# A change to a kernel

A Trainium2 kernel in raw Bass. Each change is traced through the code before it is run; then its result is given, and at the end why.

## The inputs

From the reference program:

~~~python
kernel_name = 'mk_decoder_postln_d1_seqx_r4_b5c017'
~~~

The reference program's inputs, by name, type and shape:

~~~text
x: float32 [16, 256, 512]
ctx_512: float32 [16, 256, 128]
L0_attn_Wq: float32 [512, 512]
L0_attn_bq: float32 [512]
L0_attn_Wk: float32 [512, 512]
L0_attn_bk: float32 [512]
L0_attn_Wv: float32 [512, 512]
L0_attn_bv: float32 [512]
L0_attn_Wo: float32 [512, 512]
L0_attn_bo: float32 [512]
L0_ffn_w_gate: float32 [2048, 512]
L0_ffn_w_up: float32 [2048, 512]
L0_ffn_w_down: float32 [512, 2048]
~~~

## The kernel

This version passes the check below. Parts that the changes do not touch are left out, as marked.

~~~python
from contextlib import ExitStack
import concourse.bass as bass
from concourse import mybir
ALU = mybir.AluOpType
ACT = mybir.ActivationFunctionType
F32 = mybir.dt.float32
BF16 = mybir.dt.bfloat16
FP8 = mybir.dt.float8e4
AX_X = mybir.AxisListType.X
P = 128
EPS = 1e-5
MAGIC = 1.5 * 2.0 ** 23
class Signal:
    def __init__(self, sem, per_batch, unit=1, credit=0):
        self.sem, self.per_batch, self.unit, self.credit = sem, per_batch, unit, credit
    def value(self, n, k):
        return n * (self.per_batch * self.unit) + (k + self.credit) * self.unit
def after(eng, signal, n, k=None):
    v = signal.value(n, signal.per_batch if k is None else k)
    if v > 0:
        eng.wait_ge(signal.sem, v)
def decoder_layer(nc, x, ctx, wq, bq, wk, bk, wv, bv, wo, bo, w_gate, w_up, w_down, hadamard, identity, out):
    B, L, D = x.shape
    T, DK = ctx.shape[1:]
    F = w_gate.shape[0]
    DC, FC = D // P, F // P
    LT, TT = L // P, T // P
    HD = 16
    NH, NG = D // HD, DK // HD
    GQ = NH // NG
    LIN_SCALE = float(32) ** -0.5
    SLOT = 1024
# ... lines 33 to 42 stand in the diff
            return stack.enter_context(nc.sbuf_tensor(name, shape, dt))
        def sem(name):
            return stack.enter_context(nc.semaphore(name))
        def signal(name, per_batch, unit=1, credit=0):
            return Signal(sem(name), per_batch, unit, credit)
        psum = stack.enter_context(nc.psum_tensor("psum", [P, 4, SLOT], F32))
        ident = sb("ident", [P, P])
        ident16 = sb("ident16", [P, P], BF16)
        had = sb("had", [P, P])
        magic = sb("magic", [P, 1])
# ... lines 53 to 59 stand in the diff
        gateT = sb("gateT", [P, DC, F], FP8)
        upT = sb("upT", [P, DC, F], FP8)
        downT = sb("downT", [P, FC, D], FP8)
        absum = sb("absum", [P, 16])
        abtot = sb("abtot", [P, 3])
        wscale = sb("wscale", [P, 3])
        wthr = sb("wthr", [P, 3])
        wnthr = sb("wnthr", [P, 3])
        x_in = sb("x_in", [P, LT, D])
        y1 = sb("y1", [P, 2, LT, D])
        c_in = sb("c_in", [P, TT, DK])
        work = sb("work", [P, 4, DC * L])
        xT, phiq = (work[:, i, :].rearrange("p (c l) -> p c l", c=DC) for i in (0, 3))
        elu, kv = (work[:, i, :].rearrange("p (t d) -> p t d", t=LT) for i in (1, 2))
        qp = [work[:, 1, 0:512].bitcast(BF16).rearrange("p (c l) -> p c l", c=DC),
              work[:, 1, 512:1024].bitcast(BF16).rearrange("p (c l) -> p c l", c=DC),
              work[:, 3, 0:512].bitcast(BF16).rearrange("p (c l) -> p c l", c=DC)]
# ... lines 77 to 89 stand in the diff
        attn_mem = sb("attn_mem", [P, 8192])
        qst = attn_mem[:, 0:4096].bitcast(BF16).rearrange("p (h l) -> p h l", h=NH)
        prob = attn_mem[:, 4096:8192].rearrange("p (g t s) -> p g t s", g=2, t=TT)
        mneg = sb("mneg", [P, 2, LT, NH // 2])
        mp = sb("mp", [NH // 2, 2, 2, L], BF16)
        rden = sb("rden", [P, LT, NH // 2])
        r2 = sb("r2", [P, LT, D])
        y2 = sb("y2", [P, LT, D])
        gstats = sb("gstats", [P, LT, 6])
        gmv = sb("gmv", [P, LT, 2])
        gvare = sb("gvare", [P, LT])
        grstd = sb("grstd", [P, LT])
        fstats = sb("fstats", [P, LT, 6])
        fmv = sb("fmv", [P, LT, 2])
# ... lines 104 to 121 left out
        r3 = sb("r3", [P, LT, D])
        ones = r3[:, 0, 0:P]
        q_dram = nc.dram_tensor("q_dram", (2, 3, D, L), BF16, kind="Internal").ap()
# ... lines 125 to 127 left out
        orders = {
            "sp": """c_store.0-3 t_load.2-2 t_load.0-1 x_fetch x_split-1 x_stack.0-1 c_store.1-3 x_stack.1-1 s_mT.0-1 t_load.1-1
                s_mT.1-1""",
            "pe": """s_pv.7-3/1 x_load-1/0 s_out.1-3/2 t_sum.2-3/1 x_split-2/3 t_quarter.1.3-3/2 t_quarter.2.0-3/2 x_k.0-1/1
                t_quarter.2.1-3/0 t_quarter.2.2-3/2 t_quarter.2.3-3/0 t_sum.0-2/0 x_k.1-1 x_kst.0-2/3 d_hT-3/0 d_hx-3/2
                x_v.0-1/0 x_v.1-1 d_qx-3/1 s_max.0-2/2 s_max.1-2/3 t_quarter.0.0-2/1 s_max.2-2/0 c_gate.0-3/1 s_max.3-2/2
# ... lines 134 to 165 left out
        def unit_of(name, args):
# ... lines 167 to 174 left out
            return {"x_load": "xT", "x_c": "S", "x_split": "y1T", "d_hT": "hT", "d_hx": "hx", "d_qx": "qxT"}.get(name)
        steps_of, slot_of, fills = {}, {}, []
        for engine, text in orders.items():
# ... lines 178 to 196 left out
        reader = {}
        owner = {}
        def region(u):
            return psum[:, place[u][0], :]
        def fill_begins(pe, u, n):
            slot = place[u][0]
            if slot in owner:
                batch, v = owner[slot]
                after(pe, reader[v][0], batch, reader[v][1])
            owner[slot] = (n, u)
        def fill_ends(mm, u):
            mm.then_inc(filled[chain[u], place[u][0]].sem, 1)
        def unit_filled(eng, u, n):
            slot, k = place[u]
            after(eng, filled[chain[u], slot], n, k + 1)
        consts_in = sem("consts_in")
        consts_set = sem("consts_set")
        bias_step = sem("bias_step")
        bias_set = sem("bias_set")
        raw_in = [sem(f"raw_in{m}") for m in range(4)]
        ff_in = [signal(f"ff_in{m}", 1, 16) for m in range(3)]
        sums_step = signal("sums_step", 6)
        scale_made = signal("scale_made", 6)
        lower_made = [signal(f"lower_made{k}", 6) for k in range(2)]
        tern_made = signal("tern_made", 12)
        square_filled = sem("square_filled")
        square_read = {"act": sem("square_read_act"), "dve": sem("square_read_dve")}
        wscale_made = signal("wscale_made", 3)
        weights_made = signal("weights_made", 12)
# ... lines 226 to 233 stand in the diff
        kv_made = signal("kv_made", 1)
        phiq_made = signal("phiq_made", 1)
# ... lines 236 to 241 stand in the diff
        q2_made = signal("q2_made", 1)
        q_out = [signal(f"q{i}_out", 1, 16) for i in range(3)]
        q_stacked = [signal(f"q_stacked{h}", 6, 16) for h in range(2)]
        neg_max = signal("neg_max", 16)
        m0_made = [signal(f"m0_made{h}", 1) for h in range(2)]
        m1_made = [signal(f"m1_made{h}", 1) for h in range(2)]
        m_stacked = [signal(f"m_stacked{h}", 2, 16) for h in range(2)]
        exp_made = signal("exp_made", 2 * NG)
        OT_made = signal("OT_made", NG)
        norm_step = [signal(f"norm_step{h}", 2) for h in range(2)]
        r2_made = signal("r2_made", 2)
        ln2 = signal("ln2", 5)
        rstd2 = signal("rstd2", 1)
# ... lines 255 to 263 left out
        d_made = signal("d_made", 4)
        fly = [signal(f"fly{t}", 8) for t in range(LT)]
        dT_made = signal("dT_made", 4)
        hd_made = signal("hd_made", 4)
        dscale = signal("dscale", 10)
        hd_round = signal("hd_round", 4)
        qd_made = signal("qd_made", 4)
        qdT_made = signal("qdT_made", 2)
        ln3 = signal("ln3", 8)
        rstd3 = signal("rstd3", 2)
        y3_made = signal("y3_made", 2)
        stored = [signal(f"stored{t}", 1, 16) for t in range(LT)]
        reader.update({"xT": (xT_made, 1), "K": (phik_made, 1), "V": (kv_made, 1), "Q": (phiq_made, 1),
# ... lines 277 to 283 stand in the diff
        reader.update({f"scores{u}": (exp_made, u + 1) for u in range(2 * NG)})
        reader.update({f"pv{g}": (OT_made, g + 1) for g in range(NG)})
        reader.update({f"gate{j}": (sil_made, j + 1) for j in range(4)})
        reader.update({f"up{j}": (d_made, j + 1) for j in range(4)})
        reader.update({f"dT{t}{'ab'[k]}": (dT_made, 2 * t + k + 1) for t in range(LT) for k in range(2)})
        reader.update({f"H{t}{'ab'[k]}": (hd_made, 2 * t + k + 1) for t in range(LT) for k in range(2)})
        reader.update({f"q{t}": (qdT_made, t + 1) for t in range(LT)})
        reader.update({f"dn{t}": (ln3, 4 * t + 1) for t in range(LT)})
        block = stack.enter_context(nc.Block())
        def all_batches(engine, w):
            steps = w.steps()
            for i in range(-LEAD, B + LEAD):
                for off, name, args in steps_of[engine]:
# ... lines 297 to 300 left out
        def _(sp):
            for m, w in enumerate((wq, wk, wv, wo)):
                sp.dma_start(raw_sq[m], w.rearrange("(t p) d -> p t d", p=P)).then_inc(raw_in[m], 16)
                if m == 0:
                    sp.dma_start(ident[:, :], identity).then_inc(consts_in, 16)
                    sp.dma_start(had[:, :], hadamard).then_inc(consts_in, 16)
                    for j, b in enumerate((bk, bv, bq, bo)):
                        sp.dma_start(braw[3 * j:3 * j + 3], b.rearrange("(o d) -> o d", o=1).broadcast_to([3, D]))\
# ... lines 309 to 317 left out
            class Sync:
# ... lines 319 to 326 left out
                def x_fetch(self, n):
# ... lines 328 to 330 left out
                    after(sp, k_parts, n - 1)
                    after(sp, v_made, n - 1)
                    load_context(n)
                def x_stack(self, n, h):
                    after(sp, exp_made, n - 1, 8 * (h + 1))
                    for part, blocks in enumerate(((0, 3, 5), (1, 4), (2,))):
                        after(sp, q_out[part], n)
                        for b in blocks:
                            sp.dma_start(qst[b * HD:(b + 1) * HD, 16 * h:16 * h + 16, :],
                                         q_dram[n % 2, part, 256 * h:256 * h + 256].rearrange("(h d) l -> d h l", d=HD))\
                                .then_inc(q_stacked[h].sem, 16)
                def x_split(self, n):
                    after(sp, q_stacked[0], n - 2)
                    after(sp, q_stacked[1], n - 2)
# ... lines 345 to 348 left out
                def s_mT(self, n, h):
                    after(sp, m0_made[h], n)
                    sp.dma_start(qst[KR:KR + 1, 16 * h:16 * h + 16, :], mp[:, h, 0, :]).then_inc(m_stacked[h].sem, 16)
                    after(sp, m1_made[h], n)
                    sp.dma_start(qst[KR + 1:KR + 2, 16 * h:16 * h + 16, :], mp[:, h, 1, :])\
                        .then_inc(m_stacked[h].sem, 16)
                def c_store(self, n, t):
                    after(sp, y3_made, n, t + 1)
                    sp.dma_start(out[n].rearrange("(t p) d -> p t d", p=P)[:, t, :], r3[:, t, :])\
                        .then_inc(stored[t].sem, 16)
            all_batches("sp", Sync())
            for t in range(LT):
                after(sp, stored[t], B - 1)
# ... lines 362 to 367 stand in the diff
                m, k = divmod(i, 2)
                if i >= 4:
                    pe.wait_ge(square_read[("act", "dve")[i % 2]], i // 2 - 1)
                pe.wait_ge(raw_in[m], 16)
                for dc in range(DC):
                    for e in range(2):
                        last = tr(psum[:, i % 4, (2 * dc + e) * P:(2 * dc + e + 1) * P],
                                  raw_sq[m][:, 2 * k + e, dc * P:(dc + 1) * P], ident[:, :])
                last.then_inc(square_filled, 1)
            for who in ("act", "dve"):
                pe.wait_ge(square_read[who], 4)
            class Tensor:
                def steps(self):
# ... lines 381 to 387 left out
                def t_sum(self, n, m):
# ... lines 389 to 391 left out
                    fill_ends(mm(region(u)[:, 0:1], ones, abtot[:, m:m + 1], start=True, stop=True), u)
                def t_quarter(self, n, m, k):
                    u = f"quarter{m}{k}"
                    fill_begins(pe, u, n)
                    pe.wait_ge(tern_made.sem, 4 * m + k + 1)
                    o = region(u).bitcast(BF16).rearrange("p (a b t) -> p a b t", a=4, b=4)
                    src = tern[k % 2].rearrange("p (b a t) -> p a b t", a=4, b=4)
                    for a in range(4):
                        for b in range(4):
                            last = tr(o[:, a, b, :], src[:, a, b, :], ident16[:, :])
                    fill_ends(last, u)
                def x_kst(self, n, h):
                    u = f"kst{h}"
                    fill_begins(pe, u, n)
                    after(pe, k_parts, n)
# ... lines 407 to 413 stand in the diff
                    after(pe, x_loaded, n)
                    o = region("xT").rearrange("p (c l) -> p c l", c=DC)
                    for c in range(DC):
                        for t in range(LT):
                            last = tr(o[:, c, t * P:(t + 1) * P], x_in[:, t, c * P:(c + 1) * P], ident[:, :])
                    fill_ends(last, "xT")
                def key_or_value(self, n, u, w, j, t):
# ... lines 421 to 427 stand in the diff
                        fill_ends(last, u)
                def x_k(self, n, t):
                    if t == 0:
                        after(pe, xT_made, n)
                        pe.wait_ge(bias_set, BIASES)
                    self.key_or_value(n, "K", "k", 0, t)
                def x_v(self, n, t):
                    if t == 0:
                        after(pe, xT_made, n)
                        pe.wait_ge(bias_set, BIASES)
                    self.key_or_value(n, "V", "v", 1, t)
                def x_q(self, n, e):
                    if e == 0:
                        after(pe, xT_made, n)
# ... lines 442 to 448 stand in the diff
                        fill_ends(last, "Q")
                def x_c(self, n):
                    fill_begins(pe, "S", n)
                    after(pe, kv_made, n)
                    for c in range(DC):
                        o = region("S")[:, c * L:(c + 1) * L]
                        mm(o, kv[:, 0, c * P:(c + 1) * P], upper[:, :], start=True, stop=False, skip_group_check=True)
                        last = mm(o[:, P:L], kv[:, 1, c * P:(c + 1) * P], upper[:, 0:P], start=False, stop=True,
                                  skip_group_check=True)
                    fill_ends(last, "S")
                def x_o(self, n, t):
                    if t == 0:
# ... lines 461 to 467 stand in the diff
                        fill_ends(last, "O")
                def x_split(self, n):
                    fill_begins(pe, "y1T", n)
                    after(pe, ln1, n)
                    o = region("y1T").rearrange("p (c l) -> p c l", c=DC)
                    for c in range(DC):
                        for t in range(LT):
# ... lines 475 to 488 stand in the diff
                    fill_begins(pe, u, n)
                    after(pe, neg_max, n, 8 * (h + 1))
                    for t in range(LT):
                        last = tr(region(u)[0:NH // 2, t * P:(t + 1) * P], mneg[:, h, t, :], ident[:, :])
                    fill_ends(last, u)
                def s_pv(self, n, g):
                    u = f"pv{g}"
                    fill_begins(pe, u, n)
                    if g == 0:
                        after(pe, v_made, n)
                    after(pe, exp_made, n, 2 * g + 2)
                    for t in range(TT):
                        for h in range(GQ):
                            last = mm(region(u)[32 * h:32 * h + 32, 0:L], vpad[:, t, g, :],
                                      prob[:, g % 2, t, h * L:(h + 1) * L], start=t == 0, stop=t == TT - 1,
                                      skip_group_check=True)
# ... lines 505 to 510 stand in the diff
                    fill_begins(pe, v, n)
                    for h in range(0, GQ, 2):
                        last = mm(region(v)[:, h * L:(h + 2) * L], kst[0:KM, g, t * P:(t + 1) * P],
                                  qst[0:KM, GQ * g + h:GQ * g + h + 2, :], start=True, stop=True)
                    fill_ends(last, v)
                def s_out(self, n, h):
                    u = f"out{h}"
                    fill_begins(pe, u, n)
                    after(pe, OT_made, n, 4 * (h + 1))
# ... lines 520 to 526 stand in the diff
                    after(pe, had4, n)
                    o = region("hT").rearrange("p (c l) -> p c l", c=DC)
                    for c in range(DC):
                        for t in range(LT):
                            last = tr(o[:, c, t * P:(t + 1) * P], hb2[:, t, c, :], ident[:, :])
                    fill_ends(last, "hT")
                def d_hx(self, n):
                    fill_begins(pe, "hx", n)
                    after(pe, hT_made, n)
                    for t in range(LT):
                        for c in range(DC):
                            last = mm(region("hx")[:, t * D + c * P:t * D + (c + 1) * P], hT[:, c, t * P:(t + 1) * P],
                                      had[:, :], start=True, stop=True)
                    fill_ends(last, "hx")
                def d_qx(self, n):
# ... lines 542 to 544 left out
                    for c in range(DC):
                        for t in range(LT):
                            last = tr(o[:, c, t * P:(t + 1) * P], qx[:, t, c * P:(c + 1) * P], ident16[:, :])
                    fill_ends(last, "qxT")
                def gate_or_up(self, n, u, w, j):
                    t, half = divmod(j, 2)
                    fill_begins(pe, u, n)
                    for k in range(2):
                        f0 = half * HALF + k * 512
                        for c in range(DC):
                            last = mm(region(u)[:, k * 512:(k + 1) * 512], qxT[:, c, t * P:(t + 1) * P],
# ... lines 556 to 565 left out
                def c_dT(self, n, t, k):
# ... lines 567 to 569 left out
                    for c in range(8):
                        last = tr(region(u)[:, c * P:(c + 1) * P], act_d[:, t, 8 * k + c, :], ident[:, :])
                    fill_ends(last, u)
                def c_H(self, n, t, k):
# ... lines 574 to 576 left out
                    for c in range(8):
                        last = mm(region(u)[:, c * P:(c + 1) * P], dT[:, 8 * k + c, :], had[:, :],
                                  start=True, stop=True)
                    fill_ends(last, u)
                def c_q(self, n, t):
                    u = f"q{t}"
                    fill_begins(pe, u, n)
                    for c in range(FC):
                        if c % 8 == 0:
                            after(pe, qd_made, n, 2 * t + c // 8 + 1)
                        last = tr(region(u).bitcast(BF16)[:, c * P:(c + 1) * P], qd[:, c * P:(c + 1) * P], ident16[:, :])
                    fill_ends(last, u)
                def c_dn(self, n, t):
# ... lines 590 to 592 left out
                    for c in range(FC):
                        last = mm(region(u)[:, 0:D], qdT[:, c, :], downT[:, c, :], start=c == 0, stop=c == FC - 1)
# ... lines 595 to 604 left out
        def square_copies(eng, who, copy):
            for i in range(("act", "dve").index(who), 8, 2):
                m, k = divmod(i, 2)
                eng.wait_ge(square_filled, i + 1)
                copy(wT["qkvo"[m]][:, :, 2 * k * P:(2 * k + 2) * P],
                     psum[:, i % 4, :].rearrange("p (c e) -> p c e", c=DC)).then_inc(square_read[who], 1)
        @block.scalar
        def _(act):
            def copy(dst, src):
                return nc.scalar.activation(dst, src, ACT.Copy)
# ... lines 615 to 617 left out
            act.wait_ge(consts_set, CONSTS)
            square_copies(act, "act", copy)
            class Scalar:
                def steps(self):
                    return {"t_quarter": self.t_quarter, "x_kst": self.x_kst, "x_load": self.x_load,
                            "x_k": self.x_k, "x_q": self.x_q, "x_split": self.x_split, "x_q1": self.x_q1,
                            "s_mT": self.s_mT, "s_scores": self.s_scores, "d_hT": self.d_hT, "d_hx": self.d_hx,
                            "d_round": self.d_round, "d_qx": self.d_qx, "c_gate": self.c_gate, "c_dT": self.c_dT,
                            "c_H": self.c_H, "c_round": self.c_round, "c_q": self.c_q}
                def t_quarter(self, n, m, k):
                    unit_filled(act, f"quarter{m}{k}", n)
                    src = region(f"quarter{m}{k}").bitcast(BF16).rearrange("p (a f) -> p a f", a=4)
                    dst = downT[:, 4 * k:4 * k + 4, :] if m == 2 else (gateT, upT)[m][:, :, 512 * k:512 * (k + 1)]
                    nc.scalar.activation(dst, src, ACT.Copy, saturate=False).then_inc(weights_made.sem, 1)
                def x_kst(self, n, h):
                    u = f"kst{h}"
                    after(act, exp_made, n - 1, 8 * (h + 1))
                    unit_filled(act, u, n)
# ... lines 636 to 641 stand in the diff
                def x_k(self, n, t):
                    after(act, q_out[0], n - 1)
                    after(act, q_out[1], n - 1)
                    after(act, q2_made, n - 1)
                    unit_filled(act, "K", n)
                    exp(work[:, 1, :], region("K"), bias=neg_one[:, 0:1]).then_inc(elu_made.sem, 1)
                def x_q(self, n, e):
                    after(act, phik_made, n)
                    unit_filled(act, "Q", n)
# ... lines 651 to 656 stand in the diff
                    copy(qp[1], qres).then_inc(q1_made.sem, 1)
                def s_mT(self, n, h):
                    unit_filled(act, f"mT{h}", n)
                    copy(mp[:, h, 0, :], region(f"mT{h}")[0:NH // 2, 0:L]).then_inc(m0_made[h].sem, 1)
                def s_scores(self, n, u):
                    g, t = divmod(u, TT)
                    if t == 0 and g >= 2:
                        unit_filled(act, f"pv{g - 2}", n)
                    unit_filled(act, f"scores{u}", n)
                    exp(prob[:, g % 2, t, :], region(f"scores{u}"), scale=1.0 / HD ** 0.5).then_inc(exp_made.sem, 1)
                def d_hT(self, n):
                    unit_filled(act, "hT", n)
                    copy(hT, region("hT").rearrange("p (c l) -> p c l", c=DC)).then_inc(hT_made.sem, 1)
                def d_hx(self, n):
                    unit_filled(act, "hx", n)
                    copy(hx, region("hx").rearrange("p (l d) -> p l d", l=LT)).then_inc(hx_made.sem, 1)
                def d_round(self, n):
                    after(act, xscale, n, 4)
                    for t in range(LT):
                        nc.scalar.activation(hx[:, t, :], hx[:, t, :], ACT.Identity, bias=magic[:, 0:1],
                                             scale=sc[:, 3, t:t + 1]).then_inc(hx_round.sem, 1)
                def d_qx(self, n):
                    unit_filled(act, "qxT", n)
                    copy(qxT, region("qxT").bitcast(BF16)[:, 0:1024].rearrange("p (c l) -> p c l", c=DC))\
                        .then_inc(qxT_made.sem, 1)
                def c_gate(self, n, j):
# ... lines 683 to 686 left out
                    unit_filled(act, f"gate{j}", n)
                    nc.scalar.activation(sil[:, j % 2, :], region(f"gate{j}"), ACT.Silu,
                                         scale=sc[:, 4, j // 2:j // 2 + 1]).then_inc(sil_made.sem, 1)
                def c_dT(self, n, t, k):
                    u = f"dT{t}{'ab'[k]}"
                    after(act, d_made, n)
                    unit_filled(act, u, n)
                    copy(dT[:, 8 * k:8 * k + 8, :], region(u).rearrange("p (c t) -> p c t", c=8))\
                        .then_inc(dT_made.sem, 1)
                def c_H(self, n, t, k):
# ... lines 697 to 699 left out
                    unit_filled(act, u, n)
                    copy(act_e[:, 8 * k:8 * k + 8, :], region(u).rearrange("p (c t) -> p c t", c=8))\
                        .then_inc(hd_made.sem, 1)
                def c_round(self, n, t):
                    after(act, dscale, n, 5 * t + 4)
                    for k in range(2):
                        e = act_e[:, 8 * k:8 * k + 8, :].rearrange("p c t -> p (c t)")
                        nc.scalar.activation(e, e, ACT.Identity, bias=magic[:, 0:1],
                                             scale=ds[:, 3, t:t + 1]).then_inc(hd_round.sem, 1)
                def c_q(self, n, t):
                    u = f"q{t}"
                    unit_filled(act, u, n)
                    copy(qdT[:, :, :].rearrange("p c t -> p (c t)"), region(u).bitcast(BF16)).then_inc(qdT_made.sem, 1)
            all_batches("act", Scalar())
        @block.vector
        def _(dve):
            nc.vector.memset(magic[:, :], MAGIC).then_inc(consts_set, 1)
# ... lines 717 to 727 stand in the diff
            nc.vector.tensor_tensor_scan(upper[:, 0:P], ident[:, :], ident[:, :], 0.0, ALU.add, ALU.bypass)\
                .then_inc(bias_set, 1)
            nc.vector.tensor_reduce(bmask[:, 0, :], ident[0:12, 0:12].rearrange("p (m k) -> p m k", m=NB), AX_X, ALU.add)\
                .then_inc(bias_step, 1)
            nc.vector.tensor_reduce(bmask[:, 1, 0:3], ident[0:12, 0:12].rearrange("p (m k) -> p k m", m=NB), AX_X, ALU.add)\
                .then_inc(bias_step, 1)
            dve.wait_ge(bias_step, 4)
            for m in range(NB):
                nc.vector.tensor_scalar(bsel[0:12, m, :], bsel[0:12, m, :], bmask[:, 0, m:m + 1], None, ALU.add)\
                    .then_inc(bias_set, 1)
            nc.vector.tensor_scalar(braw, braw, bmask[:, 0, 0:1], bmask[:, 0, 2:3], ALU.add, ALU.add)\
                .then_inc(bias_step, 1)
            dve.wait_ge(bias_step, 5)
            nc.vector.tensor_copy(bpart[0], braw).then_inc(bias_step, 1)
# ... lines 742 to 747 left out
            nc.vector.tensor_scalar(brow[0:12, :], bpart[0], bmask[:, 1, 0:1], None, ALU.mult).then_inc(bias_step, 1)
            dve.wait_ge(bias_step, 10)
            nc.vector.scalar_tensor_tensor(out=brow[0:12, :], in0=bpart[1], scalar=bmask[:, 1, 1:2], in1=brow[0:12, :],
                                           op0=ALU.mult, op1=ALU.add).then_inc(bias_step, 1)
            dve.wait_ge(bias_step, 11)
            nc.vector.scalar_tensor_tensor(out=brow[0:12, :], in0=bpart[2], scalar=bmask[:, 1, 2:3], in1=brow[0:12, :],
                                           op0=ALU.mult, op1=ALU.add).then_inc(bias_set, 1)
            square_copies(dve, "dve", nc.vector.tensor_copy)
            def statistics(n, signal_, first, r, st, m_v, ve, tiles):
# ... lines 757 to 766 left out
                nc.vector.tensor_scalar(ve[:, a:b], m_v[:, a:b, 1], EPS, None, ALU.add).then_inc(signal_.sem, 1)
            class Vector:
# ... lines 769 to 776 left out
                def t_abs(self, n, m):
                    dve.wait_ge(ff_in[m].sem, 16)
                    nc.vector.tensor_reduce(absum[:, :], ffn_mem[:, :].rearrange("p (a b) -> p a b", a=16), AX_X,
                                            ALU.add, apply_absolute_value=True).then_inc(sums_step.sem, 1)
                    dve.wait_ge(sums_step.sem, 2 * m + 1)
                    nc.vector.tensor_reduce(abtot[:, m:m + 1], absum[:, :], AX_X, ALU.add).then_inc(sums_step.sem, 1)
                def t_sum(self, n, m):
                    unit_filled(dve, f"sum{m}", n)
                    nc.vector.tensor_scalar(wscale[:, m:m + 1], region(f"sum{m}")[:, 0:1], 1.0 / (F * D), EPS,
# ... lines 786 to 797 left out
                def t_quarter(self, n, m, k):
                    i = 4 * m + k
                    dve.wait_ge(lower_made[k % 2].sem, i // 2 + 1)
                    if i >= 2:
                        m_, k_ = divmod(i - 2, 4)
                        unit_filled(dve, f"quarter{m_}{k_}", n)
# ... lines 804 to 810 left out
                def x_v(self, n, t):
                    unit_filled(dve, "V", n)
# ... lines 813 to 820 left out
                def x_ctx(self, n):
                    unit_filled(dve, "S", n)
                    after(dve, phiq_made, n)
                    nc.vector.scalar_tensor_tensor(out=work[:, 3, :], in0=work[:, 3, :], scalar=LIN_SCALE,
                                                   in1=region("S"), op0=ALU.mult, op1=ALU.mult)\
                        .then_inc(ctx_made.sem, 1)
                def x_o(self, n, t):
                    unit_filled(dve, "O", n)
                    after(dve, q0_made, n - 2)
                    nc.vector.tensor_tensor(y1[:, n % 2].rearrange("p l d -> p (l d)"), region("O"),
                                            x_in[:, :, :].rearrange("p l d -> p (l d)"), ALU.add).then_inc(ln1.sem, 1)
                    after(dve, ln1, n, 1)
                    statistics(n, ln1, 1, y1[:, n % 2], stats, mv, vare, (0, 1))
                def x_norm(self, n):
                    after(dve, rstd1, n)
                    for t in range(LT):
# ... lines 837 to 842 stand in the diff
                                            ALU.subtract).then_inc(qres_made.sem, 1)
                def x_q2(self, n):
# ... lines 845 to 853 stand in the diff
                    after(dve, m0_made[h], n)
                    nc.vector.tensor_tensor(mp[:, h, 1, :], region(f"mT{h}")[0:NH // 2, 0:L], mp[:, h, 0, :],
# ... lines 856 to 873 stand in the diff
                    statistics(n, ln2, 0, r2, fstats, fmv, fvare, (0, 1))
                def d_norm(self, n):
                    after(dve, rstd2, n)
                    for t in range(LT):
                        nc.vector.tensor_scalar(y2[:, t, :], r2[:, t, :], fmv[:, t, 0:1], frstd[:, t:t + 1],
                                                ALU.subtract, ALU.mult).then_inc(y2_made.sem, 1)
                def scales(self, n, sig, k, s, src, size, dequant):
                    root = float(size) ** -0.5
                    nc.vector.tensor_reduce(s[0], src, AX_X, ALU.max, apply_absolute_value=True).then_inc(sig.sem, 1)
                    after(dve, sig, n, k + 1)
                    nc.vector.tensor_scalar(s[1], s[0], root, EPS, ALU.mult, ALU.max).then_inc(sig.sem, 1)
                    after(dve, sig, n, k + 2)
                    nc.vector.reciprocal(s[2], s[1]).then_inc(sig.sem, 1)
# ... lines 887 to 891 left out
                def d_had(self, n):
# ... lines 893 to 896 left out
                    for j, op in enumerate((ALU.add, ALU.subtract)):
# ... lines 898 to 901 left out
                    for j, op in enumerate((ALU.add, ALU.subtract)):
                        nc.vector.tensor_tensor(b[:, :, j, :], a[:, :, 0, :], a[:, :, 1, :], op).then_inc(had4.sem, 1)
                def d_hx(self, n):
                    after(dve, hx_made, n)
                    self.scales(n, xscale, 0, [sc[:, j, :] for j in range(6)], hx, D, (0, 1))
                def c_up(self, n, j):
                    t, half = divmod(j, 2)
                    unit_filled(dve, f"up{j}", n)
# ... lines 910 to 917 left out
                def c_fly(self, n, t, s):
# ... lines 919 to 925 left out
                    for j, op in enumerate((ALU.add, ALU.subtract)):
# ... lines 927 to 940 left out
                def c_dn(self, n, t):
                    unit_filled(dve, f"dn{t}", n)
                    after(dve, stored[t], n - 1)
                    nc.vector.scalar_tensor_tensor(out=r3[:, t, :], in0=region(f"dn{t}")[:, 0:D], scalar=ds[:, 4, t:t + 1],
                                                   in1=y2[:, t, :], op0=ALU.mult, op1=ALU.add).then_inc(ln3.sem, 1)
# ... lines 946 to 953 left out
        def _(pool):
            def copy(dst, src):
                return nc.gpsimd.tensor_scalar(dst, src, 1.0, None, ALU.mult)
            def inverse_root(dst, src, sig):
                nc.gpsimd.tensor_tensor(dst, src, neg_half[:, 0:dst.shape[1]], ALU.pow).then_inc(sig.sem, 1)
            pool.wait_ge(consts_set, CONSTS)
            pool.wait_ge(consts_in, 16 * 6)
            class Pool:
# ... lines 962 to 972 left out
                def x_prep(self, n):
                    after(pool, c_loaded, n)
                    after(pool, kst_made[0], n - 1)
                    after(pool, kst_made[1], n - 1)
                    c = c_in[:, :, :].rearrange("p t (g o d) -> p (t g) o d", o=1, d=HD)
                    k = kst_in[:, :, :, :].rearrange("p t g r -> p (t g) r")
                    copy(k[:, :, 0:48].rearrange("p m (b d) -> p m b d", b=3),
                         c.broadcast_to([P, TT * NG, 3, HD])).then_inc(k_parts.sem, 1)
                    after(pool, k_parts, n, 1)
                    nc.gpsimd.tensor_tensor(kres[:, :, :], c[:, :, 0, :], k[:, :, 0:16], ALU.subtract)\
                        .then_inc(k_parts.sem, 1)
                    after(pool, k_parts, n, 2)
                    copy(k[:, :, 48:80].rearrange("p m (b d) -> p m b d", b=2),
                         kres[:, :, :].rearrange("p m (o d) -> p m o d", o=1)
                         .broadcast_to([P, TT * NG, 2, HD])).then_inc(k_parts.sem, 1)
# ... lines 988 to 993 stand in the diff
                    copy(vpad[:, :, :, 0:HD].rearrange("p t g d -> p (t g) d"),
                         c_in[:, :, :].rearrange("p t (g d) -> p (t g) d", d=HD)).then_inc(v_made.sem, 1)
                def x_o(self, n, t):
                    after(pool, ln1, n, 6)
                    inverse_root(rstd[:, :], vare[:, :], rstd1)
                def d_ln(self, n):
                    after(pool, ln2, n, 5)
                    inverse_root(frstd[:, :], fvare[:, :], rstd2)
                def c_dn(self, n, t):
                    after(pool, ln3, n, 4 * t + 4)
                    inverse_root(grstd[:, t:t + 1], gvare[:, t:t + 1], rstd3)
            all_batches("pool", Pool())
_INS = ["x", "ctx_512", "L0_attn_Wq", "L0_attn_bq", "L0_attn_Wk", "L0_attn_bk", "L0_attn_Wv", "L0_attn_bv",
# ... lines 1007 to 1027 left out
~~~

## The check

Each version is built for the chip and then run in the instruction-level simulator with its race detector on. The run must end, and the outputs must be finite and agree with the reference within bounds. A version can fail by a data race, a semaphore race, a deadlock, NaN or inf, wrong values, a read of memory that it has not written, or a refusal by the build. The simulator fills memory that was never written with NaN and refuses most reads of bytes that still belong to an earlier tile. The race detector takes semaphore waits and drains, with what follows from them, as order. Queue order serves between TensorE's matmuls and transposes, except in the row-tile case below; on another engine it does not order a compute instruction's write after an earlier compute instruction's read, whatever the distance. It also counts as data races, when nothing orders them, two engines on one PSUM bank and 32-partition quadrant, reads included; two matmuls from different row tiles of one tiling mode into one bank and quadrant; and two Pool instructions in which different Q7 cores both read or both write the same 16 partitions, the cores being counted from each operand's start partition. A wait on an engine's compute instruction covers its earlier compute instructions. Most reads of SBUF or PSUM bytes last written under another tensor's name are refused, padding included.

## Change 1, to the kernel above

~~~diff
--- before.py
+++ after.py
@@ -33,10 +33,11 @@
     KR = 6 * HD
     KM = KR + 2
     HALF = F // 2
-    CONSTS = 8
+    CONSTS = 10
     LEAD = 4
     BIASES = 7
     NB = 4
+    NOT = 5
     assert (L, T, D, F, DK) == (256, 256, 512, 2048, 128)
     with ExitStack() as stack:
         def sb(name, shape, dt=F32):
@@ -53,7 +54,7 @@
         neg_half = sb("neg_half", [P, LT])
         wT = {m: sb(f"wT_{m}", [P, DC, D]) for m in "qkvo"}
         brow = sb("brow", [P, D], BF16)
-        bsel = sb("bsel", [P, NB, L], BF16)
+        bsel = sb("bsel", [P, NB, 1], BF16)
         upper = sb("upper", [P, L])
         neg_one = sb("neg_one", [P, 1])
         bmask = sb("bmask", [12, 2, NB])
@@ -77,13 +78,15 @@
         qres = work[:, 2, :].rearrange("p (c l) -> p c l", c=DC)
         braw, bres = (work[0:12, 0, D * i:D * (i + 1)] for i in range(2))
         bpart = [work[0:12, 1, 256 * i:256 * (i + 1)].bitcast(BF16) for i in range(3)]
-        OT = sb("OT", [P, NG, L])
-        att = sb("att", [P, LT, D // 2])
+        OT = sb("OT", [P, NOT, L])
+        yT = sb("yT", [P, DC, L])
+        k2 = sb("k2", [P, 2, 2, T])
+        even = sb("even", [P, 2])
         stats = sb("stats", [P, LT, 6])
         mv = sb("mv", [P, LT, 2])
         vare = sb("vare", [P, LT])
         rstd = sb("rstd", [P, LT])
-        kst_in = sb("kst_in", [P, TT, NG, 100], BF16)
+        kst_in = sb("kst_in", [P, TT, NG, 132], BF16)
         kres = sb("kres", [P, TT * NG, HD])
         vpad = sb("vpad", [P, TT, NG, 32])
         kst = sb("kst", [P, NG, T], BF16)
@@ -226,8 +229,8 @@
         x_loaded = signal("x_loaded", 1, 16)
         c_loaded = signal("c_loaded", 1, 16)
         v_made = signal("v_made", 1)
-        k_parts = signal("k_parts", 4)
-        kst_made = [signal(f"kst_made{h}", 1) for h in range(2)]
+        k_parts = signal("k_parts", 5)
+        kst_made = [signal(f"kst_made{h}", 3) for h in range(2)]
         xT_made = signal("xT_made", 1)
         elu_made = signal("elu_made", 2)
         phik_made = signal("phik_made", 1)
@@ -236,6 +239,7 @@
         ctx_made = signal("ctx_made", 1)
         ln1 = signal("ln1", 8)
         rstd1 = signal("rstd1", 1)
+        yT_made = signal("yT_made", 1)
         q0_made = signal("q0_made", 1)
         qres_made = signal("qres_made", 1)
         q1_made = signal("q1_made", 1)
@@ -277,7 +281,7 @@
                        "S": (ctx_made, 1), "O": (ln1, 1), "y1T": (qres_made, 1),
                        "hT": (hT_made, 1), "hx": (hx_made, 1), "qxT": (qxT_made, 1)})
         for h in range(2):
-            reader.update({f"kst{h}": (kst_made[h], 1), f"mT{h}": (m1_made[h], 1), f"out{h}": (norm_step[h], 2)})
+            reader.update({f"kst{h}": (kst_made[h], 3), f"mT{h}": (m1_made[h], 1), f"out{h}": (norm_step[h], 2)})
         reader.update({f"sum{m}": (wscale_made, m + 1) for m in range(3)})
         reader.update({f"quarter{m}{k}": (weights_made, 4 * m + k + 1) for m in range(3) for k in range(4)})
         reader.update({f"max{u}": (neg_max, u + 1) for u in range(16)})
@@ -362,6 +366,8 @@
         @block.tensor
         def _(pe):
             mm, tr = nc.tensor.matmul, nc.tensor.transpose
+            def bias_rows(j, width):
+                return bsel[:, j, :].broadcast_to([P, width])
             pe.wait_ge(consts_in, 16 * 6)
             pe.wait_ge(consts_set, CONSTS)
             for i in range(8):
@@ -407,7 +413,15 @@
                     o = region(u).bitcast(BF16)[:, 0:1024].rearrange("p (g t) -> p g t", g=4)
                     for g in range(4):
                         for t in range(TT):
-                            last = tr(o[0:KM, g, t * P:(t + 1) * P], kst_in[:, t, 4 * h + g, 0:KM], ident16[:, :])
+                            tr(o[0:KM, g, t * P:(t + 1) * P], kst_in[:, t, 4 * h + g, 0:KM], ident16[:, :])
+                    o = region(u)[:, 512:1024].rearrange("p (c t) -> p c t", c=2)
+                    for c in range(2):
+                        for t in range(TT):
+                            for k in (0, 48, 100):
+                                for i in range(4):
+                                    last = mm(o[32 * i:32 * i + 32, c, t * P:(t + 1) * P],
+                                              kst_in[:, t, 4 * h + 2 * c + i // 2, k:k + 32], ident16[:, :],
+                                              start=k == 0, stop=k == 100, skip_group_check=True)
                     fill_ends(last, u)
                 def x_load(self, n):
                     fill_begins(pe, "xT", n)
@@ -421,7 +435,7 @@
                     if t == 0:
                         fill_begins(pe, u, n)
                     o = region(u)[:, t * D:(t + 1) * D]
-                    mm(o, bsel[:, j, 0:P], brow[:, :], start=True, stop=False)
+                    mm(o, bias_rows(j, P), brow[:, :], start=True, stop=False)
                     for c in range(DC):
                         last = mm(o, xT[:, c, t * P:(t + 1) * P], wT[w][:, c, :], start=False, stop=c == DC - 1)
                     if t == LT - 1:
@@ -442,7 +456,7 @@
                         pe.wait_ge(bias_set, BIASES)
                         fill_begins(pe, "Q", n)
                     o = region("Q")[:, e * L:(e + 1) * L]
-                    mm(o, brow[:, e * P:(e + 1) * P], bsel[:, 2, :], start=True, stop=False)
+                    mm(o, brow[:, e * P:(e + 1) * P], bias_rows(2, L), start=True, stop=False)
                     for c in range(DC):
                         last = mm(o, wT["q"][:, c, e * P:(e + 1) * P], xT[:, c, :], start=False, stop=c == DC - 1)
                     if e == DC - 1:
@@ -461,7 +475,7 @@
                         fill_begins(pe, "O", n)
                         after(pe, ctx_made, n)
                     o = region("O")[:, t * D:(t + 1) * D]
-                    mm(o, bsel[:, 3, 0:P], brow[:, :], start=True, stop=False)
+                    mm(o, bias_rows(3, P), brow[:, :], start=True, stop=False)
                     for c in range(DC):
                         last = mm(o, phiq[:, c, t * P:(t + 1) * P], wT["o"][:, c, :], start=False, stop=c == DC - 1)
                     if t == LT - 1:
@@ -475,14 +489,15 @@
                             last = tr(o[:, c, t * P:(t + 1) * P], y1[:, n % 2, t, c * P:(c + 1) * P], ident[:, :])
                     fill_ends(last, "y1T")
                 def s_max(self, n, u):
-                    h, t, g = u // 8, u // 4 % 2, 4 * (u // 8) + u % 4
+                    h, t, c, e = u // 8, u // 4 % 2, u // 2 % 2, u % 2
                     if u % 8 == 0:
-                        after(pe, q_stacked[h], n)
+                        after(pe, yT_made, n)
                         after(pe, kst_made[h], n)
                     fill_begins(pe, f"max{u}", n)
-                    for i in range(GQ):
-                        last = mm(region(f"max{u}")[:, i * T:(i + 1) * T], qst[0:KR, GQ * g + i, t * P:(t + 1) * P],
-                                  kst[0:KR, g, :], start=True, stop=True)
+                    for i in range(4):
+                        rows = slice(32 * i, 32 * i + 32)
+                        last = mm(region(f"max{u}")[:, i * T:(i + 1) * T], yT[rows, 2 * h + c, t * P:(t + 1) * P],
+                                  k2[rows, c, e, :], start=True, stop=True, skip_group_check=True)
                     fill_ends(last, f"max{u}")
                 def s_mT(self, n, h):
                     u = f"mT{h}"
@@ -505,6 +520,7 @@
                     fill_ends(last, u)
                 def s_scores(self, n, u):
                     if u % 8 == 0:
+                        after(pe, q_stacked[u // 8], n)
                         after(pe, m_stacked[u // 8], n)
                     g, t = divmod(u, TT)
                     v = f"scores{u}"
@@ -520,7 +536,7 @@
                     for t in range(LT):
                         for g in range(4):
                             last = tr(region(u)[:, t * D + g * P:t * D + (g + 1) * P],
-                                      OT[:, 4 * h + g, t * P:(t + 1) * P], ident[:, :])
+                                      OT[:, (4 * h + g) % NOT, t * P:(t + 1) * P], ident[:, :])
                     fill_ends(last, u)
                 def d_hT(self, n):
                     fill_begins(pe, "hT", n)
@@ -636,6 +652,10 @@
                     copy(kst[0:KM, 4 * h:4 * h + 4, :],
                          region(u).bitcast(BF16)[0:KM, 0:1024].rearrange("p (g t) -> p g t", g=4))\
                         .then_inc(kst_made[h].sem, 1)
+                    after(act, neg_max, n - 1 + h, 16 - 8 * h)
+                    for e in range(2):
+                        nc.scalar.activation(k2[:, :, e, :], region(u)[:, 512:1024].rearrange("p (c t) -> p c t", c=2),
+                                             ACT.Copy, scale=even[:, e:e + 1]).then_inc(kst_made[h].sem, 1)
                 def x_load(self, n):
                     unit_filled(act, "xT", n)
                     copy(work[:, 0, :], region("xT")).then_inc(xT_made.sem, 1)
@@ -651,6 +671,8 @@
                     exp(work[:, 1, :], region("Q"), bias=neg_one[:, 0:1]).then_inc(elu_made.sem, 1)
                 def x_split(self, n):
                     unit_filled(act, "y1T", n)
+                    after(act, neg_max, n - 1)
+                    copy(yT[:, :, :], region("y1T").rearrange("p (c l) -> p c l", c=DC)).then_inc(yT_made.sem, 1)
                     copy(qp[0], region("y1T").rearrange("p (c l) -> p c l", c=DC)).then_inc(q0_made.sem, 1)
                 def x_q1(self, n):
                     after(act, qres_made, n)
@@ -717,11 +739,13 @@
             nc.vector.memset(ones, 1.0).then_inc(consts_set, 1)
             nc.vector.memset(neg_half[:, :], -0.5).then_inc(consts_set, 1)
             nc.vector.memset(neg_one[:, :], -1.0).then_inc(consts_set, 1)
-            nc.vector.memset(kst_in[:, :, :, KR:], 1.0).then_inc(consts_set, 1)
+            nc.vector.memset(kst_in[:, :, :, KR:100], 1.0).then_inc(consts_set, 1)
             nc.vector.memset(vpad[:, :, :, HD:HD + 1], 1.0).then_inc(consts_set, 1)
             nc.vector.memset(vpad[:, :, :, HD + 1:], 0.0).then_inc(consts_set, 1)
             dve.wait_ge(consts_in, 16 * 6)
             nc.vector.tensor_copy(ident16[:, :], ident[:, :]).then_inc(consts_set, 1)
+            nc.vector.tensor_reduce(even[:, :], ident[:, :].rearrange("p (r e d) -> p e r d", r=4, e=2),
+                                    mybir.AxisListType.XY, ALU.add).then_inc(consts_set, 2)
             nc.vector.memset(brow[:, :], 0.0).then_inc(bias_step, 1)
             nc.vector.memset(bsel[:, :, :], 0.0).then_inc(bias_step, 1)
             nc.vector.memset(upper[:, P:L], 1.0).then_inc(bias_set, 1)
@@ -837,6 +861,7 @@
                         nc.vector.tensor_scalar(y1[:, n % 2, t, :], y1[:, n % 2, t, :], mv[:, t, 0:1], rstd[:, t:t + 1],
                                                 ALU.subtract, ALU.mult).then_inc(ln1.sem, 1)
                 def x_split(self, n):
+                    after(dve, yT_made, n)
                     after(dve, q0_made, n)
                     after(dve, ln1, n)
                     nc.vector.tensor_tensor(qres, region("y1T").rearrange("p (c l) -> p c l", c=DC), qp[0],
@@ -845,9 +870,9 @@
                     after(dve, q1_made, n)
                     nc.vector.tensor_tensor(qp[2], qres, qp[1], ALU.subtract).then_inc(q2_made.sem, 1)
                 def s_max(self, n, u):
-                    h, t, g = u // 8, u // 4 % 2, u % 4
+                    h, t, c, e = u // 8, u // 4 % 2, u // 2 % 2, u % 2
                     unit_filled(dve, f"max{u}", n)
-                    nc.vector.tensor_reduce(mneg[:, h, t, GQ * g:GQ * (g + 1)],
+                    nc.vector.tensor_reduce(mneg[:, h, t, 8 * c + e:8 * c + 8:2],
                                             region(f"max{u}").rearrange("p (h t) -> p h t", h=GQ), AX_X, ALU.max,
                                             negate=True).then_inc(neg_max.sem, 1)
                 def s_mT(self, n, h):
@@ -856,18 +881,21 @@
                                             ALU.subtract).then_inc(m1_made[h].sem, 1)
                 def s_pv(self, n, g):
                     unit_filled(dve, f"pv{g}", n)
-                    nc.vector.tensor_copy(OT[:, g, :], region(f"pv{g}")[:, 0:L]).then_inc(OT_made.sem, 1)
+                    if g >= NOT:
+                        unit_filled(dve, "out0", n)
+                    nc.vector.tensor_copy(OT[:, g % NOT, :], region(f"pv{g}")[:, 0:L]).then_inc(OT_made.sem, 1)
                 def s_out(self, n, h):
                     u = f"out{h}"
                     unit_filled(dve, u, n)
                     o = region(u).rearrange("p (t h c) -> p t h c", t=LT, h=NH // 2)
                     nc.vector.reciprocal(rden[:, :, :], o[:, :, :, HD]).then_inc(norm_step[h].sem, 1)
                     after(dve, norm_step[h], n, 1)
-                    nc.vector.tensor_tensor(att[:, :, :].rearrange("p t (h d) -> p t h d", h=NH // 2), o[:, :, :, 0:HD],
+                    att = r2[:, :, 256 * h:256 * h + 256]
+                    nc.vector.tensor_tensor(att.rearrange("p t (h d) -> p t h d", h=NH // 2), o[:, :, :, 0:HD],
                                             rden[:, :, :].rearrange("p t (h o) -> p t h o", o=1)
                                             .broadcast_to([P, LT, NH // 2, HD]), ALU.mult).then_inc(norm_step[h].sem, 1)
                     after(dve, norm_step[h], n, 2)
-                    nc.vector.tensor_tensor(r2[:, :, 256 * h:256 * h + 256], att[:, :, :],
+                    nc.vector.tensor_tensor(att, att,
                                             y1[:, n % 2, :, 256 * h:256 * h + 256], ALU.add).then_inc(r2_made.sem, 1)
                 def d_ln(self, n):
                     after(dve, r2_made, n)
@@ -988,6 +1016,10 @@
                     after(pool, k_parts, n, 3)
                     nc.gpsimd.tensor_tensor(k[:, :, 80:96], kres[:, :, :], k[:, :, 48:64], ALU.subtract)\
                         .then_inc(k_parts.sem, 1)
+                    after(pool, k_parts, n, 4)
+                    copy(k[:, :, 100:132].rearrange("p m (b d) -> p m b d", b=2),
+                         k[:, :, 80:96].rearrange("p m (o d) -> p m o d", o=1)
+                         .broadcast_to([P, TT * NG, 2, HD])).then_inc(k_parts.sem, 1)
                 def s_copy(self, n):
                     after(pool, c_loaded, n)
                     after(pool, OT_made, n - 1)
~~~

### Trace

1. Hunks in order.
- Constants: `CONSTS` goes from 8 to 10, `NOT = 5`.
- SBUF: `bsel` is now [P, NB, 1]. `OT` has 5 planes and `att` is gone. `yT`, `k2` and `even` are new. `kst_in` rows widen from 100 to 132.
- Semaphores: `k_parts` 5 per batch, `kst_made[h]` 3 per batch, `yT_made` new. The reader of `kst{h}` becomes count 3.
- PE: `bias_rows` in three bias matmuls; `x_kst` gains a second part in columns 512:1024 of its slot; `s_max` uses 32-row operands from `yT` and `k2`; `s_scores` waits on `q_stacked`; `s_out` reads `OT` modulo 5.
- Act: `x_kst` writes `k2` twice, `x_split` writes `yT`.
- DVE: the `even` reduce, the memset bound, an extra wait in `x_split`, `mneg` strided, `s_pv` modulo 5, `s_out` using `r2` in place of `att`.
- Pool: a fifth `x_prep` instruction, a copy into columns 100:132.

2. Constants. The eight earlier increments remain, and the `even` reduce adds 2, which gives 10 = `CONSTS`. It reads `ident` after `dve.wait_ge(consts_in, 16 * 6)`. The view "p e r d" reduced over r and d gives even[p, e] = 1 exactly when (p // 16) % 2 == e. Act waits `consts_set >= CONSTS` before using it. This is ordered and correct.

3. Bias. Is a [P,1] slice broadcast over a width legal? It is a free-dimension step of 0 inside the partition, with dim 0 untouched. Every column of the old `bsel` plane m got the same mask value per row, from a memset and then `bmask[:, 0, m:m + 1]`, so the product is unchanged.

4. `kst_in` columns. 0:48 hold the high part three times, 48:80 the middle twice, 80:96 the low once, 96:100 ones, and 100:132 the low twice. The fifth instruction, a copy, waits `after(pool, k_parts, n, 4)`, which covers the write of 80:96. PE waits the full `k_parts`, now 5. The slices k:k+32 for k = 0, 48, 100 are high, middle and low, each doubled. All bytes are written before the read.

5. `x_kst` matmuls. The output is `region(u)[:, 512:1024]`, the second bank of the two-bank slot, fp32. The operands span 128 rows, so there is only one row tile; i picks the column tile, hence quadrant i. For (c,t) = (0,0): k=0 starts quadrants 0 to 3, k=48 adds, k=100 adds and stops. Then (0,1) starts, which clears bits but not the finished data. No group is open when another starts in its quadrant. The sum is the recombined k. The transposes stay in the first bank.

6. Act `k2`. For h=0 the wait is neg_max of batch n-1 at 16; for h=1 it is neg_max of batch n at 8. So the half-0 maxima have been taken, and with them the PE reads of `k2`, before the overwrite. Three increments match `kst_made` = 3. Could the h=1 wait make a cycle? It needs `s_max.0-7` of the same batch before act's `x_kst.1`. The act and later PE orders are left out, so this stays open.

7. `s_max` arithmetic. Row 32i + 16e + d of chunk 2h+c is head 8(2h+c)+2i+e, whose group is 4h+2c+i//2. That is the group `x_kst` laid down. With the mask e, the other head's rows contribute zero. `mneg[..., 8 * c + e:8 * c + 8:2]` has four elements: for c=0,e=1 they are 1,3,5,7, and for c=1,e=0 they are 8,10,12,14. The values agree.

8. `s_max` placement in the array and in PSUM. The lines are `rows = slice(32 * i, 32 * i + 32)` and `mm(region(f"max{u}")[:, i * T:(i + 1) * T], yT[rows, ...], k2[rows, c, e, :], ...)`. The Trainium skill's TensorE page takes the row tile from the operands' start partition, so i = 0,1,2,3 are row tiles 0, 32, 64, 96 of one tiling mode (K=32, M=128). T = 256 fp32 is 1024 bytes, so:
- i=0 covers bytes 0 to 1023 and i=1 covers 1024 to 2047, both in the slot's first bank.
- i=2 and i=3 both lie in the second.

Every output covers 128 partitions, so all four quadrants. Is anything between i=0 and i=1? The loop body holds only the matmul; no wait, no semaphore. Queue order on TensorE is no order across row tiles of one tiling mode. The PSUM page of the Trainium skill has two TensorE writes from different row tiles into one bank × quadrant raise a collision error, or give silently wrong sums at very small widths. The columns being disjoint does not help, since the guard is by bank and quadrant. `skip_group_check=True` concerns groups, not this. The same pair recurs for u = 0, a middle u = 7, and u = 15. The old code used `qst[0:KR, ...]` with 98-row storage from partition 0, one row tile, and had no such pair.

9. Remaining places. `s_pv`: g=5,6,7 reuse planes 0,1,2 after `unit_filled(dve, "out0", n)`, when PE has read planes 0 to 3. `out1` reads (4+g)%5 = 4,0,1,2, which is right. `s_out` writes `att` in `r2` after the norm_step wait at 1, then adds in place after the wait at 2. `yT` is rewritten after neg_max of batch n-1 is complete, and DVE's `x_split` waits `yT_made` before reading the same y1T banks. `q_stacked` moved to `s_scores`, the remaining PE reader of `qst`.

10. Space: `yT` +4 KiB, `k2` +4, `kst_in` +1, `OT` -3, `att` -2, `bsel` about -2, so about 2 KiB of growth; the total cannot be formed from the printed lines.

11. Weighing. The row-tile pair in `s_max` is met on every schedule at the very first `max0`. The possible cycle of step 6 rests on unseen orders and is only possible. The forecast is a data race in PSUM between the i=0 and i=1 matmuls of `s_max`.

Verdict before the run: it fails with a data race (chance of passing: 5 in 100).

### Result

The version failed with a data race.

~~~text
PsumBankConflict: PSUM bank conflict (core 0): PE WRITE(psum) and the earlier PE WRITE(psum) both use PSUM bank 4, partitions 0-31, and nothing orders them: the earlier instruction is PE instruction #224 and engine PE is only synchronized with PE instructions through #213. PSUM collision: two Tensor Engine matmuls from different row tiles (stationary operands at SBUF partitions 0 and 32, tiling mode 32x128) write the same PSUM bank quadrant (partitions 0-127 and 0-127) without ordering. The PE array runs different row tiles of one tiling mode concurrently; on trn2 this is NRT error 1004 (PSUM_COLLISION) at 4 or more fp32 columns per matmul and silently wrong sums at 1-2 columns.
Prior Instruction I-1064 :  PE Matmult wait:S[ctx_made]>=1 out=[dt.float32@psum_set+2048:[[4096, 128], [1, 256]]] in=[dt.float32@k2_set:[[1024, 32], [1, 256]], dt.float32@yT_set:[[1024, 32], [1, 128]]] start_tensor_calc=True stop_tensor_calc=True tile_size=(32, 128) tile_position=(0, 0) 
Current Instruction I-1065 :  PE Matmult out=[dt.float32@psum_set+2304:[[4096, 128], [1, 256]]] in=[dt.float32@k2_set+32768:[[1024, 32], [1, 256]], dt.float32@yT_set+32768:[[1024, 32], [1, 128]]] start_tensor_calc=True stop_tensor_calc=True tile_size=(32, 128) tile_position=(32, 0) 
~~~

## Trying a fix

Step 8 found this fault. I-1064 and I-1065 are i=0 and i=1 of `s_max`: row tiles 0 and 32, starting at columns 2048 and 2304 of bank 4, with nothing between them. A repair must give each row tile its own bank; pairing both values of e does so.

~~~diff
--- before.py
+++ after.py
@@ -490,13 +490,15 @@
                     fill_ends(last, "y1T")
                 def s_max(self, n, u):
-                    h, t, c, e = u // 8, u // 4 % 2, u // 2 % 2, u % 2
+                    h, t, c, pair = u // 8, u // 4 % 2, u // 2 % 2, u % 2
                     if u % 8 == 0:
                         after(pe, yT_made, n)
                         after(pe, kst_made[h], n)
                     fill_begins(pe, f"max{u}", n)
-                    for i in range(4):
+                    for j in range(2):
+                        i = 2 * pair + j
                         rows = slice(32 * i, 32 * i + 32)
-                        last = mm(region(f"max{u}")[:, i * T:(i + 1) * T], yT[rows, 2 * h + c, t * P:(t + 1) * P],
-                                  k2[rows, c, e, :], start=True, stop=True, skip_group_check=True)
+                        last = mm(region(f"max{u}")[:, 2 * j * T:2 * (j + 1) * T],
+                                  yT[rows, 2 * h + c, t * P:(t + 1) * P],
+                                  k2[rows, c, :, :], start=True, stop=True, skip_group_check=True)
                     fill_ends(last, f"max{u}")
                 def s_mT(self, n, h):
@@ -871,7 +873,7 @@
                     nc.vector.tensor_tensor(qp[2], qres, qp[1], ALU.subtract).then_inc(q2_made.sem, 1)
                 def s_max(self, n, u):
-                    h, t, c, e = u // 8, u // 4 % 2, u // 2 % 2, u % 2
+                    h, t, g = u // 8, u // 4 % 2, u % 4
                     unit_filled(dve, f"max{u}", n)
-                    nc.vector.tensor_reduce(mneg[:, h, t, 8 * c + e:8 * c + 8:2],
+                    nc.vector.tensor_reduce(mneg[:, h, t, GQ * g:GQ * (g + 1)],
                                             region(f"max{u}").rearrange("p (h t) -> p h t", h=GQ), AX_X, ALU.max,
                                             negate=True).then_inc(neg_max.sem, 1)
~~~

Each matmul now writes 512 fp32 columns, one full bank, and the two row tiles of a unit use different banks. Reuse of a slot still waits for its reader. Output block 2j + e is head 8c + 4*pair + 2j + e, so the contiguous `mneg` slice matches. Counts and space are unchanged. The remaining risk is a hidden cycle through the `k2`, `yT` or `out0` waits, which rests on left-out orders; it weighs less than the closed race. Chance of passing: 82 in 100.

The patched version passed the check.

The pass confirms that the bank conflict is gone and that no deadlock shows under the real orders. The patched version was not run on a chip. The patch cures the fault and gives up four row tiles per unit for two. "starting at columns 2048 and 2304 of bank 4" is false: these are element offsets in `psum`, columns 0 and 256 of that bank. "must give each row tile its own bank" is too strong: a semaphore wait between the two matmuls would also serve.

## Why change 1 failed

The rule comes from the message and from the PSUM page of the Trainium skill: queue order does not separate row tiles of one tiling mode, and the guard is bank and quadrant, not columns. Before the change, every matmul of a unit read `qst[0:KR, ...]` and `kst[0:KR, g, :]` from partition 0. That is one row tile, where queue order suffices.

A chip would be harmed: at 256 columns the message and the skill both give error 1004.

The trace in hindsight. Step 8 decided it, with the right pair, bank sharing and cause. One side remark in it is false: "with 98-row storage". The old matmul read `qst[0:KR, ...]`, 96 rows, of `attn_mem` with P = 128 partitions; only 98 rows (KM) are filled through `qst`. The conclusion of a single row tile stands.

Step 6 left a cycle open on left-out orders. The patched version keeps the `neg_max` wait in act's `x_kst`, and its run ended, so that wait closes no cycle under the real orders. Step 10's growth recounts to 2064 bytes per partition, which fits "about 2 KiB".

To carry over. When matmuls take operands of fewer rows at different start partitions, and so fall in different row tiles, list for each row tile the PSUM bank and quadrants it writes. Check that no two row tiles of one tiling mode write the same quadrant of the same bank unless a wait or an explicit drain orders them; disjoint columns are not enough.
